# A change to a kernel

A Trainium2 kernel in Tile for eight cores. Each change is traced through the code before it is run; then its result is given, and at the end why.

## The inputs

From the reference program:

~~~python
kernel_name = 'mk_audio_tower_d1_tok_audfeat512_r4_164f15'
~~~

The reference program's inputs, by name, type and shape, before any split over the cores:

~~~text
x: bfloat16 [64, 512, 128]
L0_tok_W0: bfloat16 [128, 1024]
L0_tok_b0: bfloat16 [128]
L0_tok_pos0: bfloat16 [1, 127, 128]
L0_tok_W1: bfloat16 [128, 2048]
L0_tok_b1: bfloat16 [128]
L0_tok_pos1: bfloat16 [1, 63, 128]
L0_tok_W2: bfloat16 [128, 4096]
L0_tok_b2: bfloat16 [128]
L0_tok_pos2: bfloat16 [1, 31, 128]
L0_tok_scale_emb: bfloat16 [3, 128]
L0_attn_W_qkv: bfloat16 [128, 1536]
L0_attn_W_out: bfloat16 [512, 128]
L0_attn_b_out: bfloat16 [128]
L0_ffn_gate_w: bfloat16 [8, 128]
L0_ffn_gate_b: bfloat16 [8]
L0_ffn_sw1: bfloat16 [2, 512, 128]
L0_ffn_sb1: bfloat16 [2, 512]
L0_ffn_sw2: bfloat16 [2, 128, 512]
L0_ffn_sb2: bfloat16 [2, 128]
L0_ffn_rw1: bfloat16 [8, 512, 128]
L0_ffn_rb1: bfloat16 [8, 512]
L0_ffn_rw2: bfloat16 [8, 128, 512]
L0_ffn_rb2: bfloat16 [8, 128]
~~~

## The kernel

This version passes the check below.

~~~python
import numpy as np
import concourse.tile as tile
from concourse import mybir, bass
AX = ("core_a", "core_b", "hbm")
BF = mybir.dt.bfloat16
F32 = mybir.dt.float32
H16 = mybir.dt.float16
ALU = mybir.AluOpType
ACT = mybir.ActivationFunctionType
X = mybir.AxisListType.X
NT = 221
G = 4
GC = 2 * NT
SEG = [(0, 127, 4, 8), (127, 63, 8, 16), (190, 31, 16, 32)]
def input_shard_spec():
    return {"x": (AX, None, None)}
def kernel(tc, ins, outs):
    nc = tc.nc
    out = outs[0]
    PS = bass.MemoryType.PSUM
    from contextlib import ExitStack
    es = ExitStack()
    with es:
        cp = es.enter_context(tc.tile_pool(name="const", bufs=1))
        wk = es.enter_context(tc.tile_pool(name="work", bufs=2))
        zp = es.enter_context(tc.tile_pool(name="zp", bufs=4, space=PS))
        mp = es.enter_context(tc.tile_pool(name="mp", bufs=3, space=PS))
        rp = es.enter_context(tc.tile_pool(name="rp", bufs=1, space=PS))
        ident = nc.inline_tensor(np.eye(128, dtype=np.float32), name="ident_np")
        idb = cp.tile([128, 128], BF, name="idb")
        nc.gpsimd.dma_start(idb[:], ident[:])
        idh = cp.tile([128, 128], H16, name="idh")
        nc.vector.tensor_copy(idh[:], idb[:])
        mhalf = cp.tile([128, 4], F32, name="mhalf")
        nc.vector.memset(mhalf[:], -0.5)
        ones1 = cp.tile([1, 128], BF, name="ones1")
        nc.vector.memset(ones1[:], 1.0)
        xT = cp.tile([128, 1, 4096], BF, name="xT")
        WT = [cp.tile([128, 8 * 2 ** i, 128], BF, name=f"WT{i}") for i in range(3)]
        xf = ins["x"].rearrange("b t f -> (b t) f")
        nc.sync.dma_start_transpose(xT[:, :, 0:2048], xf[0:2048, :])
        for i in range(3):
            nc.sync.dma_start_transpose(WT[i][:], ins[f"L0_tok_W{i}"][:, :])
        xv = xT[:].rearrange("p o (b t) -> p (o b) t", t=512)
        posT = cp.tile([128, NT], F32, name="posT")
        for i, (o, n, s, T) in enumerate(SEG):
            pt = cp.tile([128, 128], BF, name=f"pt{i}")
            nc.gpsimd.dma_start(pt[:n, :], ins[f"L0_tok_pos{i}"][0, :, :])
            bs = cp.tile([128, 2], BF, name=f"bs{i}")
            nc.gpsimd.dma_start(bs[:, 0:1], ins[f"L0_tok_b{i}"][:].rearrange("(d o) -> d o", o=1))
            nc.gpsimd.dma_start(bs[:, 1:2], ins["L0_tok_scale_emb"][i, :].rearrange("(d o) -> d o", o=1))
            ps = mp.tile([128, 512], BF, name="mm")
            nc.tensor.transpose(ps[:, :n], pt[:n, :], idb[:n, :n])
            bsum = wk.tile([128, 1], F32, name="bsum")
            nc.vector.tensor_tensor(bsum[:], bs[:, 0:1], bs[:, 1:2], op=ALU.add)
            nc.vector.tensor_scalar(posT[:, o:o + n], ps[:, :n], bsum[:], None, op0=ALU.add)
        wqkv = cp.tile([128, 1536], BF, name="wqkv")
        nc.gpsimd.dma_start(wqkv[:], ins["L0_attn_W_qkv"][:, :])
        hT = cp.tile([128, 8, 256], H16, name="hT")
        nc.vector.memset(hT[:, :, NT:], 0.0)
        hTok = cp.tile([128, 8, 2, 128], H16, name="hTok")
        h2 = cp.tile([128, 8, 2, 128], F32, name="h2")
        fin = cp.tile([128, 8, 256], BF, name="fin")
        W1T = cp.tile([128, 10, 512], BF, name="W1T")
        W2T = cp.tile([128, 4, 10, 128], BF, name="W2T")
        b1T = cp.tile([128, 40], F32, name="b1T")
        gwT = cp.tile([128, 8], BF, name="gwT")
        gb = cp.tile([128, 8], BF, name="gb")
        sb2 = cp.tile([2, 128], BF, name="sb2")
        ones2 = cp.tile([2, 128], BF, name="ones2")
        rb2 = cp.tile([8, 128], BF, name="rb2")
        def load_ffn():
            nc.sync.dma_start_transpose(W1T[:, 0:2, :].rearrange("p e f -> p (e f)").unsqueeze(1), ins["L0_ffn_sw1"].rearrange("e f d -> (e f) d"))
            nc.sync.dma_start_transpose(W1T[:, 2:10, :].rearrange("p e f -> p (e f)").unsqueeze(1), ins["L0_ffn_rw1"].rearrange("e f d -> (e f) d"))
            nc.sync.dma_start_transpose(W2T[:, :, 0:2, :].rearrange("p c e d -> p c (e d)"), ins["L0_ffn_sw2"].rearrange("e d f -> (e d) f"))
            nc.sync.dma_start_transpose(W2T[:, :, 2:10, :].rearrange("p c e d -> p c (e d)"), ins["L0_ffn_rw2"].rearrange("e d f -> (e d) f"))
            b1n = cp.tile([40, 128], BF, name="b1n")
            nc.scalar.dma_start(b1n[0:8, :], ins["L0_ffn_sb1"].rearrange("e (c p) -> (e c) p", p=128))
            nc.scalar.dma_start(b1n[8:40, :], ins["L0_ffn_rb1"].rearrange("e (c p) -> (e c) p", p=128))
            ps = mp.tile([128, 512], BF, name="mm")
            nc.tensor.transpose(ps[:, :40], b1n[:], idb[:40, :40])
            nc.vector.tensor_copy(b1T[:], ps[:, :40])
            gwn = cp.tile([8, 128], BF, name="gwn")
            nc.scalar.dma_start(gwn[:], ins["L0_ffn_gate_w"][:, :])
            ps = mp.tile([128, 512], BF, name="mm")
            nc.tensor.transpose(ps[:, :8], gwn[:], idb[:8, :8])
            nc.vector.tensor_copy(gwT[:], ps[:, :8])
            nc.scalar.dma_start(gb[:], ins["L0_ffn_gate_b"].rearrange("(o d) -> o d", o=1).to_broadcast([128, 8]))
            nc.scalar.dma_start(sb2[:], ins["L0_ffn_sb2"][:, :])
            nc.vector.memset(ones2[:], 1.0)
            nc.scalar.dma_start(rb2[:], ins["L0_ffn_rb2"][:, :])
        def embed(H, step=4):
            for i, (o, n, s, T) in enumerate(SEG):
                ps = mp.tile([128, 512], F32, name="mm")
                for t in range(T):
                    nc.tensor.matmul(ps[:, :4 * n].rearrange("p (b n) -> p b n", b=4), WT[i][:, t, :],
                                     xv[:, 4 * H:4 * H + 4, t:t + s * (n - 1) + 1:s], start=t == 0, stop=t == T - 1)
                    if t % step == step - 1 and t < T - 1:
                        yield
                for g in range(2):
                    ov = hT[:, 4 * H + 2 * g:4 * H + 2 * g + 2, o:o + n]
                    iv = ps[:, 2 * g * n:2 * (g + 1) * n].rearrange("p (b n) -> p b n", b=2)
                    pv = posT[:, o:o + n].unsqueeze(1).to_broadcast([128, 2, n])
                    nc.vector.tensor_tensor(ov, iv, pv, op=ALU.add)
                yield
        def layernorm(src, dst, tag, n=4):
            st = wk.tile([128, 4, 6], F32, name="st" + tag)
            mv = wk.tile([128, 4, 2], F32, name="mv" + tag)
            for c in range(n):
                nc.vector.bn_stats(st[:, c, :], src[:, c, :])
            for c in range(n):
                nc.vector.bn_aggr(mv[:, c, :], st[:, c, :])
            rs = wk.tile([128, 4], F32, name="rs" + tag)
            nc.gpsimd.tensor_scalar(rs[:, :n], mv[:, :n, 1], 1e-5, None, op0=ALU.add)
            nc.gpsimd.tensor_tensor(rs[:, :n], rs[:, :n], mhalf[:, :n], op=ALU.pow)
            yield
            for c in range(n):
                nc.vector.tensor_scalar(dst[:, c, :], src[:, c, :], mv[:, c, 0:1], rs[:, c:c + 1], op0=ALU.subtract, op1=ALU.mult)
        def run(*gens):
            gens = [list_steps(x) for x in gens]
            pos = [0.0] * len(gens)
            live = [True] * len(gens)
            while any(live):
                k = min((i for i in range(len(gens)) if live[i]), key=lambda i: pos[i])
                try:
                    if len(gens[k]) > 2:
                        with tc.high_priority(offset=gens[k][2]):
                            next(gens[k][0])
                    else:
                        next(gens[k][0])
                    pos[k] += 1.0 / gens[k][1]
                except StopIteration:
                    live[k] = False
        def list_steps(x):
            return x
        def take(it, n):
            for _ in range(n):
                try:
                    yield next(it)
                except StopIteration:
                    return
        run((embed(0, 99), 3))
        wout = cp.tile([128, 4, 128], BF, name="wout")
        nc.gpsimd.dma_start(wout[:], ins["L0_attn_W_out"].rearrange("(c p) d -> p c d", p=128))
        bout = cp.tile([128, 128], BF, name="bout")
        nc.gpsimd.dma_start(bout[:], ins["L0_attn_b_out"].rearrange("(o d) -> o d", o=1).to_broadcast([128, 128]))
        NA = 4
        Abuf = [cp.tile([128, 8, 256], H16, name=f"A{i}") for i in range(NA)]
        for a in Abuf:
            nc.vector.memset(a[:], 0.0)
        k8 = np.arange(1, 9, dtype=np.float32)
        invk_np = nc.inline_tensor(np.tile(1.0 / k8, (128, 4)).astype(np.float32), name="invk_np")
        invk = cp.tile([128, 32], F32, name="invk")
        nc.gpsimd.dma_start(invk[:], invk_np[:])
        rst_np = nc.inline_tensor(np.tile((np.arange(8) != 0).astype(np.float32), (128, 4)), name="rst_np")
        rst = cp.tile([128, 32], F32, name="rst")
        nc.gpsimd.dma_start(rst[:], rst_np[:])
        def const(name, arr, dt):
            t = cp.tile(list(arr.shape), dt, name=name)
            src = nc.inline_tensor(np.ascontiguousarray(arr.astype(np.float32)), name=name + "_np")
            nc.gpsimd.dma_start(t[:], src[:])
            return t
        r128 = np.arange(128)
        tri = const("tri", r128[:, None] < r128[None, :], H16)
        iota16 = const("iota16", np.tile(np.arange(1, 17), (128, 1)), F32)
        hmask = const("hmask", -1.0 * ((r128[:, None] // 16) == (np.arange(512)[None, :] // 64)).reshape(128, 4, 128), F32)
        k16 = np.arange(16)
        invk16 = const("invk16", np.tile(1.0 / (k16 + 1), (128, 1)), F32)
        rst16 = const("rst16", np.tile(k16 != 0, (128, 1)), F32)
        ones128 = cp.tile([128, 128], H16, name="ones128")
        nc.vector.memset(ones128[:], 1.0)
        errA = cp.tile([128, 8, 16], F32, name="errA")
        errS = cp.tile([128, 8], F32, name="errS")
        c8b = [cp.tile([128, 2, 8, 8], F32, name=f"c8_{i}") for i in range(2)]
        ntb = [cp.tile([128, 2, 8], F32, name=f"nt_{i}") for i in range(2)]
        smb = [cp.tile([128, 2, 8], F32, name=f"sm8_{i}") for i in range(2)]
        Pzb = [cp.tile([128, 2, 4, 64], H16, name=f"Pz_{i}") for i in range(2)]
        for i in range(2):
            nc.gpsimd.memset(c8b[i][:], 0.0)
            nc.gpsimd.memset(ntb[i][:], -1.0)
            nc.gpsimd.memset(smb[i][:], 0.0)
            nc.gpsimd.memset(Pzb[i][:], 0.0)
        ebase = cp.tile([128, 32], F32, name="ebase")
        nc.gpsimd.memset(ebase[:], float(np.e))
        qkv = {}
        OTs = {}
        ATd = {}
        IM = (128, NT - 128)
        xnTs = {}
        lastT = [None]
        def tk(t, b0, nb):
            return t[:, b0:b0 + nb].rearrange("p b c d -> p (b c) d")
        def preA(g):
            hg = tk(hTok, 2 * g, 2)
            hTf = hT[:, 2 * g:2 * g + 2].rearrange("p b t -> p (b t)")
            if g == 0:
                pt = mp.tile([128, 512], H16, name="mm")
                for c in range(4):
                    nc.tensor.transpose(pt[:, c * 128:(c + 1) * 128], hTf[:, c * 128:(c + 1) * 128], idh[:])
                nc.scalar.copy(hg.rearrange("p c d -> p (c d)"), pt[:])
            else:
                nc.sync.dma_start_transpose(hg, hTf)
            yield
            xn = wk.tile([128, 4, 128], H16, name="xn")
            yield from layernorm(hg, xn[:], "1")
            nc.gpsimd.tensor_tensor(tk(h2, 2 * g, 2), hg, bout[:].unsqueeze(1).to_broadcast([128, 4, 128]), op=ALU.add)
            xnT = wk.tile([128, 512], H16, name="xnT")
            xnTs[g] = xnT
            if g == 0:
                pt = mp.tile([128, 512], H16, name="mm")
                for c in range(4):
                    nc.tensor.transpose(pt[:, c * 128:(c + 1) * 128], xn[:, c, :], idh[:])
                nc.scalar.copy(xnT[:], pt[:])
            else:
                for c in range(4):
                    lastT[0] = nc.sync.dma_start_transpose(xnT[:, c * 128:(c + 1) * 128].unsqueeze(1), xn[:, c, :])
            yield
        def preB(g):
            xnT = xnTs[g]
            qk = wk.tile([128, 8, GC], H16, name="qk")
            v = wk.tile([128, 2, 2, 512], H16, name="v")
            qkv[g] = (qk, v)
            work = [("q", c, 0) for c in (0, 4, 1, 5, 2, 6, 3, 7)] + [("v", b, jc) for b in range(2) for jc in range(2)]
            for i in range(0, 12, 2):
                for kind, c, jc in work[i:i + 2]:
                    ps = mp.tile([128, 512], F32, name="mm")
                    if kind == "q":
                        nc.tensor.matmul(ps[:, :GC].rearrange("p (b n) -> p b n", b=2), wqkv[:, c * 128:(c + 1) * 128], xnT[:].rearrange("p (b t) -> p b t", b=2)[:, :, :NT], start=True, stop=True)
                        nc.scalar.activation(qk[:, c, :], ps[:, :GC], ACT.Copy, scale=0.125 if c < 4 else 1.0)
                    else:
                        nc.tensor.matmul(ps[:IM[jc], :], xnT[:, c * 256 + jc * 128:c * 256 + jc * 128 + IM[jc]], wqkv[:, 1024:1536], start=True, stop=True)
                        nc.scalar.activation(v[:IM[jc], c, jc, :], ps[:IM[jc], :], ACT.Copy)
                yield
        def s1all():
            zs = {}
            def zmm(q):
                B, r = divmod(q, 4)
                it, quad = divmod(r, 2)
                g, b = divmod(B, 2)
                qk = qkv[g][0]
                im = IM[it]
                z = [zp.tile([128, 512], F32, name="z") for _ in range(2)]
                zs[q] = z
                for hp in range(2):
                    for par in range(2):
                        c = quad * 2 + hp
                        nc.tensor.matmul(z[par][:im, hp * NT:(hp + 1) * NT],
                                         qk[par * 64:par * 64 + 64, c, b * NT + it * 128:b * NT + it * 128 + im],
                                         qk[par * 64:par * 64 + 64, 4 + c, b * NT:(b + 1) * NT], start=True, stop=True)
            zmm(0)
            for q in range(32):
                B, r = divmod(q, 4)
                it, quad = divmod(r, 2)
                im = IM[it]
                A = Abuf[(2 * B + it) % NA]
                c8 = c8b[B % 2]
                nt = ntb[B % 2]
                sm8 = smb[B % 2]
                z = zs.pop(q)
                if q < 31:
                    zmm(q + 1)
                for par in range(2):
                    for hp in range(2):
                        nc.vector.max(c8[:im, it, quad * 4 + hp * 2 + par, :], z[par][:im, hp * NT:(hp + 1) * NT])
                q4 = slice(quad * 4, quad * 4 + 4)
                cs = wk.tile([128, 4, 8], F32, name="cs")
                csf = cs[:im].rearrange("p a b -> p (a b)")
                nc.vector.tensor_tensor_scan(csf, rst[:im], c8[:im, it, q4, :].rearrange("p a b -> p (a b)"), 0.0, op0=ALU.mult, op1=ALU.add)
                nc.vector.scalar_tensor_tensor(csf, csf, -1.0, invk[:im], op0=ALU.add, op1=ALU.mult)
                nc.vector.tensor_reduce(nt[:im, it, q4], cs[:im], axis=X, op=ALU.max, negate=True)
                yield
                for par in range(2):
                    for hp in range(2):
                        hh = quad * 4 + hp * 2 + par
                        nc.scalar.activation(A[:im, hh, :NT], z[par][:im, hp * NT:(hp + 1) * NT], ACT.Relu, bias=nt[:im, it, hh:hh + 1], accum_out=sm8[:im, it, hh:hh + 1])
                if quad == 1:
                    AT = wk.tile([128, 16, 128], H16, name="AT", bufs=4)
                    ir = 128 if it == 0 else 96
                    nc.sync.dma_start_transpose(AT[:, :, :ir], A[:ir].rearrange("p h j -> p (h j)"))
                    ATd.setdefault(B, []).append(AT)
                yield
        def s2(B):
            g, b = divmod(B, 2)
            qk, v = qkv[g]
            A2 = [Abuf[(2 * B + it) % NA] for it in range(2)]
            c8 = c8b[B % 2]
            nt = ntb[B % 2]
            Pz = Pzb[B % 2]
            fl = wk.tile([128, 2, 8], H16, name="fl")
            nc.vector.tensor_scalar(fl[:], smb[B % 2][:], 1.0001, None, op0=ALU.is_gt)
            pr_ = rp.tile([128, 512], F32, name="mm")
            nc.tensor.matmul(pr_[:, 0:8], tri[:], fl[:, 0, :], start=True, stop=True)
            nc.tensor.matmul(pr_[:, 8:16], tri[:], fl[:, 1, :], start=True, stop=False)
            nc.tensor.matmul(pr_[:, 8:16], ones128[:], fl[:, 0, :], start=False, stop=True)
            yield
            sid = errA[:, B]
            nc.vector.scalar_tensor_tensor(sid, pr_[:, 0:16], 1.0, fl[:].rearrange("p a b -> p (a b)"), op0=ALU.add, op1=ALU.mult)
            diag = Pz[:].rearrange("p i b x -> p (i b) x")
            dg = bass.AP(diag.tensor, diag.offset, [diag.ap[0], [64, 8], [48, 2], [1, 16]])
            Pc = wk.tile([128, 16, 16], H16, name="Pc")
            nc.vector.tensor_tensor(Pc[:], iota16[:].unsqueeze(1).to_broadcast([128, 16, 16]), sid.unsqueeze(2).to_broadcast([128, 16, 16]), op=ALU.is_equal)
            nc.gpsimd.tensor_copy(dg, Pc[:].rearrange("p (a b) x -> p a b x", b=2))
            yield
            pT = rp.tile([128, 512], H16, name="mm")
            for it in range(2):
                nc.tensor.transpose(pT[:, it * 128:(it + 1) * 128], Pc[:, it * 8:(it + 1) * 8, :].rearrange("p h x -> p (h x)"), idh[:])
            yield
            PT = wk.tile([128, 256], H16, name="PT")
            nc.scalar.copy(PT[:], pT[:, :256])
            R = rp.tile([128, 512], F32, name="mm")
            for it in range(2):
                for par in range(2):
                    for blk in range(4):
                        nc.tensor.matmul(R[blk * 32:blk * 32 + 32, :NT], Pz[:IM[it], it, blk, par * 32:par * 32 + 32], A2[it][:IM[it], blk * 2 + par, :NT],
                                         start=(it == 0 and par == 0), stop=(it == 1 and par == 1), skip_group_check=True, tile_position=(0, blk * 32))
            yield
            c16 = wk.tile([128, 16], F32, name="c16")
            z2 = wk.tile([128, NT], F32, name="z2")
            nc.vector.max(c16[:, 0:8], R[:, :NT])
            nc.vector.match_replace(z2[:], c16[:, 0:8], R[:, :NT], -1e30)
            nc.vector.max(c16[:, 8:16], z2[:])
            yield
            cs2 = wk.tile([128, 16], F32, name="cs2")
            nc.vector.tensor_tensor_scan(cs2[:], rst16[:], c16[:], 0.0, op0=ALU.mult, op1=ALU.add)
            nc.vector.scalar_tensor_tensor(cs2[:], cs2[:], -1.0, invk16[:], op0=ALU.add, op1=ALU.mult)
            delta = wk.tile([128, 1], F32, name="delta")
            nc.vector.tensor_reduce(delta[:], cs2[:], axis=X, op=ALU.max)
            nc.vector.tensor_scalar(delta[:], delta[:], 0.0, None, op0=ALU.max)
            nc.gpsimd.tensor_tensor(errS[:, B:B + 1], c16[:, 15:16], delta[:], op=ALU.subtract)
            Rm = wk.tile([128, 256], H16, name="Rm")
            nc.vector.tensor_scalar(Rm[:, :NT], R[:, :NT], delta[:], None, op0=ALU.min)
            yield
            pR = rp.tile([128, 512], H16, name="mm")
            for jc in range(2):
                nc.tensor.transpose(pR[:IM[jc], jc * 128:(jc + 1) * 128], Rm[:, jc * 128:jc * 128 + IM[jc]], idh[:])
            yield
            RT = wk.tile([128, 256], H16, name="RT")
            nc.scalar.copy(RT[:, :128], pR[:, :128])
            nc.scalar.copy(RT[:IM[1], 128:], pR[:IM[1], 128:256])
            yield
            pO = rp.tile([128, 512], F32, name="mm")
            for jc in range(2):
                for blk in range(4):
                    nc.tensor.matmul(pO[blk * 32:blk * 32 + 32, :128], RT[:IM[jc], jc * 128 + blk * 32:jc * 128 + blk * 32 + 32], v[:IM[jc], b, jc, blk * 128:(blk + 1) * 128],
                                     start=jc == 0, stop=jc == 1, skip_group_check=True, tile_position=(0, blk * 32))
            yield
            Ou = wk.tile([128, 128], F32, name="Ou")
            nc.scalar.copy(Ou[:], pO[:, :128])
            Oc = wk.tile([128, 4, 128], H16, name="Oc")
            nc.gpsimd.tensor_tensor(Oc[:], Ou[:].unsqueeze(1).to_broadcast([128, 4, 128]), hmask[:], op=ALU.mult)
            yield
            ATs = ATd[B]
            OT = wk.tile([128, 4, NT], H16, name="OT")
            for p2 in range(2):
                ps = mp.tile([128, 512], F32, name="mm")
                for pp in range(2):
                    pr = p2 * 2 + pp
                    nc.tensor.matmul(ps[:, pp * NT:(pp + 1) * NT], Oc[:, pr, :], PT[:, :NT], start=True, stop=False, skip_group_check=True)
                    for it in range(2):
                        im = IM[it]
                        for jc in range(2):
                            jn = IM[jc]
                            for par in range(2):
                                h = pr * 2 + par
                                nc.tensor.matmul(ps[par * 64:par * 64 + 64, pp * NT + it * 128:pp * NT + it * 128 + im],
                                                 v[:jn, b, jc, h * 64:(h + 1) * 64], ATs[it][:jn, h * 2 + jc, :im],
                                                 start=False, stop=jc == 1, skip_group_check=True)
                yield
                nc.vector.tensor_copy(OT[:, p2 * 2:p2 * 2 + 2, :], ps[:, :2 * NT].rearrange("p (a n) -> p a n", a=2))
            ps = mp.tile([128, 512], F32, name="mm")
            outproj(ps, OT)
            yield
            for c in range(2):
                nc.vector.tensor_tensor(h2[:IM[c], B, c], ps[:IM[c], c * 128:(c + 1) * 128], h2[:IM[c], B, c], op=ALU.add)
        def outproj(ps, OT):
            for c in range(2):
                for k in range(4):
                    nc.tensor.matmul(ps[:IM[c], c * 128:(c + 1) * 128], OT[:, k, c * 128:c * 128 + IM[c]], wout[:, k, :], start=k == 0, stop=k == 3)
        heads = {}
        def head(key, src, nb):
            nC = 2 * nb
            xn = wk.tile([128, 4, 128], H16, name="xn2")
            yield from layernorm(src, xn[:], "2", nC)
            yield
            pt = mp.tile([128, 512], H16, name="mm")
            for c in range(nC):
                nc.tensor.transpose(pt[:, c * 128:(c + 1) * 128], xn[:, c, :], idh[:])
            yield
            xT2 = wk.tile([128, 512], H16, name="xT2")
            nc.vector.tensor_copy(xT2[:, :nC * 128], pt[:, :nC * 128])
            yield
            pg = mp.tile([128, 512], F32, name="mm")
            for c in range(nC):
                nc.tensor.matmul(pg[:, c * 8:(c + 1) * 8], xT2[:, c * 128:(c + 1) * 128], gwT[:], start=True, stop=True)
            yield
            lg = wk.tile([128, nC, 8], F32, name="lg" + str(nb))
            nc.vector.tensor_tensor(lg[:], pg[:, :nC * 8].rearrange("p (c e) -> p c e", e=8), gb[:].unsqueeze(1).to_broadcast([128, nC, 8]), op=ALU.add)
            m8 = wk.tile([128, nC, 8], F32, name="m8" + str(nb))
            for c in range(nC):
                nc.vector.max(m8[:, c, :], lg[:, c, :])
            ex = wk.tile([128, nC, 8], F32, name="ex" + str(nb))
            nc.vector.tensor_tensor(ex[:], lg[:], m8[:, :, 0:1].to_broadcast([128, nC, 8]), op=ALU.subtract)
            nc.scalar.activation(ex[:], ex[:], ACT.Tanh, scale=0.5)
            yield
            den = wk.tile([128, nC, 8], F32, name="den" + str(nb))
            nc.vector.tensor_scalar(den[:], ex[:], -1.0, 1.0, op0=ALU.mult, op1=ALU.add)
            nc.vector.reciprocal(den[:], den[:])
            nc.vector.scalar_tensor_tensor(ex[:], ex[:], 1.0, den[:], op0=ALU.add, op1=ALU.mult)
            sm = wk.tile([128, nC], F32, name="sm" + str(nb))
            nc.vector.tensor_reduce(sm[:], ex[:], axis=X, op=ALU.add)
            nc.vector.reciprocal(sm[:], sm[:])
            mk = wk.tile([128, nC, 8], F32, name="mk" + str(nb))
            nc.vector.tensor_tensor(mk[:], lg[:], m8[:, :, 1:2].to_broadcast([128, nC, 8]), op=ALU.is_ge)
            nc.vector.tensor_tensor(ex[:], ex[:], mk[:], op=ALU.mult)
            cwt = wk.tile([128, nC, 8], F32, name="cwt" + str(nb))
            nc.vector.tensor_tensor(cwt[:], ex[:], sm[:].unsqueeze(2).to_broadcast([128, nC, 8]), op=ALU.mult)
            cwb = wk.tile([128, nC, 8], BF, name="cwb" + str(nb))
            nc.vector.tensor_copy(cwb[:], cwt[:])
            yield
            pcw = mp.tile([128, 512], BF, name="mm")
            for c in range(nC):
                nc.tensor.transpose(pcw[:8, c * 128:(c + 1) * 128], cwb[:, c, :], idb[:])
            yield
            cwT = wk.tile([8, 512], BF, name="cwT")
            nc.vector.tensor_copy(cwT[:, :nC * 128], pcw[:8, :nC * 128])
            heads[key] = (xT2, cwt, cwT)
            yield
        def body(key, h2g, fing, nb, wide=False):
            xT2, cwt, cwT = heads[key]
            nC = 2 * nb
            xv2 = xT2[:, :nb * 256].rearrange("p (b t) -> p b t", b=nb)[:, :, :NT]
            acc = wk.tile([128, 4, 128], F32, name="acc")
            hrs = {}
            pend = []
            def w1(e, half):
                if half == 0:
                    hrs[e] = wk.tile([128, 4, GC], H16, name="hr", bufs=3)
                hr = hrs[e]
                for c in (2 * half, 2 * half + 1):
                    ps = (zp if wide else mp).tile([128, 512], F32, name="z" if wide else "mm")
                    nc.tensor.matmul(ps[:, :nb * NT].rearrange("p (b n) -> p b n", b=nb), W1T[:, e, c * 128:(c + 1) * 128], xv2, start=True, stop=True)
                    nc.scalar.activation(hr[:, c, :nb * NT], ps[:, :nb * NT], ACT.Gelu, bias=b1T[:, e * 4 + c:e * 4 + c + 1])
            def w2(ps, es_, cs):
                for c in cs:
                    cm = IM[c % 2]
                    o = ps[:cm, c * 128:(c + 1) * 128]
                    first = True
                    if es_[0] == 0:
                        nc.tensor.matmul(o, ones2[:, :cm], sb2[:], start=True, stop=False)
                        nc.tensor.matmul(o, cwT[:, c * 128:c * 128 + cm], rb2[:], start=False, stop=False)
                        first = False
                    for ee in es_:
                        for k in range(4):
                            nc.tensor.matmul(o, hrs[ee][:, k, c // 2 * NT + c % 2 * 128:c // 2 * NT + c % 2 * 128 + cm], W2T[:, k, ee, :], start=first, stop=(ee == es_[-1] and k == 3))
                            first = False
            def comb(ps, e):
                if e == 1:
                    pv = ps[:].rearrange("p (b c d) -> p b c d", c=2, d=128)
                    av = acc[:].rearrange("p (b c) d -> p b c d", c=2)
                    hv = h2g.rearrange("p (b c) d -> p b c d", c=2)
                    for c in range(2):
                        nc.vector.tensor_tensor(av[:IM[c], :nb, c], pv[:IM[c], :nb, c], hv[:IM[c], :, c], op=ALU.add)
                else:
                    for c in range(nC):
                        cm = IM[c % 2]
                        dst = acc[:cm, c, :] if e < 9 else fing[:cm, c // 2, c % 2 * 128:c % 2 * 128 + 128]
                        nc.vector.scalar_tensor_tensor(dst, ps[:cm, c * 128:(c + 1) * 128], cwt[:cm, c, e - 2:e - 1], acc[:cm, c, :], op0=ALU.mult, op1=ALU.add)
            ps = None
            for e in range(11):
                if ps is not None:
                    comb(ps, e - 2)
                    ps = None
                if e < 10:
                    w1(e, 0)
                    yield
                    w1(e, 1)
                if e >= 2:
                    ps = mp.tile([128, 512], F32, name="mm")
                    w2(ps, [0, 1] if e == 2 else [e - 1], range(nC))
                yield
            comb(ps, 9)
        nc.gpsimd.memset(fin[:, :, 128:], 0.0)
        run((preA(0), 3))
        run((preB(0), 7))
        nc.sync.dma_start_transpose(xT[:, :, 2048:], xf[2048:, :])
        E1 = embed(1)
        def drain(gen):
            for _ in gen:
                pass
        def slow():
            invf = wk.tile([128, 224], F32, name="invf", bufs=1)
            inv_np = nc.inline_tensor(np.tile(1.0 / np.arange(1, 225), (128, 1)).astype(np.float32), name="invf_np")
            nc.sync.dma_start(invf[:], inv_np[:])
            with tc.For_i(0, G, 1) as gi:
                hg = hTok[:, bass.ds(gi * 2, 2)].rearrange("p b c d -> p (b c) d")
                h2g = h2[:, bass.ds(gi * 2, 2)].rearrange("p b c d -> p (b c) d")
                fing = fin[:, bass.ds(gi * 2, 2)]
                xn = wk.tile([128, 4, 128], H16, name="xn")
                drain(layernorm(hg, xn[:], "1"))
                nc.gpsimd.tensor_tensor(h2g, hg, bout[:].unsqueeze(1).to_broadcast([128, 4, 128]), op=ALU.add)
                xnT = wk.tile([128, 512], H16, name="xnT")
                pt = mp.tile([128, 512], H16, name="mm")
                for c in range(4):
                    nc.tensor.transpose(pt[:, c * 128:(c + 1) * 128], xn[:, c, :], idh[:])
                nc.scalar.copy(xnT[:], pt[:])
                xnTs["s"] = xnT
                drain(preB("s"))
                qk, v = qkv["s"]
                for b in range(2):
                    OT = wk.tile([128, 4, NT], H16, name="OT")
                    ATs = []
                    for it in range(2):
                        im = IM[it]
                        zc = wk.tile([128, 8, 256], F32, name="zc", tag="every")
                        cf = wk.tile([128, 8, 256], F32, name="cf", tag="every")
                        zz = []
                        for quad in range(2):
                            z = [zp.tile([128, 512], F32, name="z") for _ in range(2)]
                            zz.append(z)
                            for hp in range(2):
                                for par in range(2):
                                    c = quad * 2 + hp
                                    nc.tensor.matmul(z[par][:im, hp * NT:(hp + 1) * NT],
                                                     qk[par * 64:par * 64 + 64, c, b * NT + it * 128:b * NT + it * 128 + im],
                                                     qk[par * 64:par * 64 + 64, 4 + c, b * NT:(b + 1) * NT], start=True, stop=True)
                            for hp in range(2):
                                for par in range(2):
                                    nc.scalar.copy(zc[:im, quad * 4 + hp * 2 + par, :NT], z[par][:im, hp * NT:(hp + 1) * NT])
                        with tc.For_i(0, 28, 1) as r:
                            for h in range(8):
                                m = wk.tile([128, 8], F32, name="m8s")
                                nc.vector.max(m[:im], zc[:im, h, :NT])
                                nc.vector.match_replace(zc[:im, h, :NT], m[:im], zc[:im, h, :NT], -1e30)
                                nc.vector.tensor_copy(cf[:im, h, bass.ds(r * 8, 8)], m[:im])
                        ntf = wk.tile([128, 8], F32, name="ntf")
                        for h in range(8):
                            nc.vector.tensor_tensor_scan(cf[:im, h, :224], ones128[:im, 0:1].to_broadcast([im, 224]), cf[:im, h, :224], 0.0, op0=ALU.mult, op1=ALU.add)
                            nc.vector.scalar_tensor_tensor(cf[:im, h, :224], cf[:im, h, :224], -1.0, invf[:im], op0=ALU.add, op1=ALU.mult)
                        nc.vector.tensor_reduce(ntf[:im], cf[:im, :, :224], axis=X, op=ALU.max, negate=True)
                        A = Abuf[it]
                        for h in range(8):
                            nc.scalar.activation(A[:im, h, :NT], zz[h // 4][h % 2][:im, (h % 4) // 2 * NT:((h % 4) // 2 + 1) * NT], ACT.Relu, bias=ntf[:im, h:h + 1])
                        AT = wk.tile([128, 16, 128], H16, name="AT", bufs=4)
                        ATs.append(AT)
                        for q in range(4):
                            pt = mp.tile([128, 512], H16, name="mm")
                            for j in range(4):
                                hj = q * 4 + j
                                nc.tensor.transpose(pt[:, j * 128:j * 128 + im], A[:im, hj // 2, hj % 2 * 128:hj % 2 * 128 + 128], idh[:im, :im])
                            nc.vector.tensor_copy(AT[:, q * 4:q * 4 + 4, :im], pt[:].rearrange("p (a i) -> p a i", a=4)[:, :, :im])
                    for p2 in range(2):
                        ps = mp.tile([128, 512], F32, name="mm")
                        for pp in range(2):
                            pr = p2 * 2 + pp
                            for it in range(2):
                                im = IM[it]
                                for jc in range(2):
                                    jn = IM[jc]
                                    for par in range(2):
                                        h = pr * 2 + par
                                        nc.tensor.matmul(ps[par * 64:par * 64 + 64, pp * NT + it * 128:pp * NT + it * 128 + im],
                                                         v[:jn, b, jc, h * 64:(h + 1) * 64], ATs[it][:jn, h * 2 + jc, :im],
                                                         start=jc == 0, stop=jc == 1, skip_group_check=True)
                        nc.vector.tensor_copy(OT[:, p2 * 2:p2 * 2 + 2, :], ps[:, :2 * NT].rearrange("p (a n) -> p a n", a=2))
                    ps = mp.tile([128, 512], F32, name="mm")
                    outproj(ps, OT)
                    for c in range(2):
                        nc.vector.tensor_tensor(h2g[:IM[c], 2 * b + c], ps[:IM[c], c * 128:(c + 1) * 128], h2g[:IM[c], 2 * b + c], op=ALU.add)
                drain(head("s", h2g, 2))
                drain(body("s", h2g, fing, 2, True))
        if True:
            S1 = s1all()
            U = [(0, 2), (2, 2), (4, 2), (6, 1), (7, 1)]
            F = {}
            def hd(u):
                b0, nb = U[u]
                yield from head(u, tk(h2, b0, nb), nb)
                F[u] = body(u, tk(h2, b0, nb), fin[:, b0:b0 + nb], nb, u >= 3)
            def chain(*gens):
                for x in gens:
                    yield from x() if callable(x) else x
            for k in range(9):
                jobs = []
                if k < 8:
                    jobs.append((take(S1, 8), 8))
                if k >= 1:
                    jobs.append((s2(k - 1), 15))
                if k == 0:
                    def late():
                        for _ in range(4):
                            yield
                        yield from preA(1)
                    jobs.append((late(), 7))
                if k <= 1:
                    jobs.append((take(E1, 7 + 99 * k), 7))
                if k % 2 == 0 and 2 <= k <= 4:
                    jobs.append((preA((k + 2) // 2), 3))
                if k % 2 == 1 and k < 7:
                    jobs.append((preB((k + 1) // 2), 9))
                if k in (3, 5, 7):
                    f = (k - 3) // 2
                    jobs.append((chain(hd(f), lambda f=f: take(F[f], 8 if k == 7 else 5)), 17 if k == 7 else 14))
                if k in (4, 6):
                    jobs.append((take(F[(k - 4) // 2], 11), 11))
                if k in (5, 7):
                    jobs.append((F[(k - 5) // 2], 7))
                if k == 8:
                    jobs.append((F[2], 14))
                    jobs.append((chain(hd(3), lambda: take(F[3], 3)), 14))
                run(*jobs)
                if k == 0:
                    with tc.issue_after(lastT[0].ins):
                        load_ffn()
            run((hd(4), 9), (F[3], 18))
            run((F[4], 21))
        eb = wk.tile([128, 2], F32, name="eb")
        nc.vector.tensor_reduce(eb[:, 0:1], errA[:].rearrange("p a b -> p (a b)"), axis=X, op=ALU.max)
        nc.vector.tensor_scalar(eb[:, 0:1], eb[:, 0:1], 16.5, None, op0=ALU.is_gt)
        nc.vector.tensor_reduce(eb[:, 1:2], errS[:], axis=X, op=ALU.max)
        ebh = wk.tile([128, 1], H16, name="ebh")
        nc.vector.scalar_tensor_tensor(ebh[:], eb[:, 1:2], 0.0, eb[:, 0:1], op0=ALU.is_gt, op1=ALU.max)
        pe_ = mp.tile([128, 512], F32, name="mm")
        nc.tensor.matmul(pe_[:, 0:1], ones128[:], ebh[:], start=True, stop=True)
        nc.vector.tensor_copy(fin[96:128, 7, 128:129], pe_[96:128, 0:1])
        ov = out.rearrange("(r b) t d -> r (b t) d", r=8)
        def publish(u):
            b0, nb = U[u]
            every = wk.tile([128, 8, nb * 256], BF, name=f"every{nb}", tag="every")
            with tc.collective(replica_groups=[list(range(8))], shared_outs=[every[:]], sems=1) as cc:
                inc = cc.remote_dma_broadcast_einops(every[:], fin[:, b0:b0 + nb].rearrange("p b f -> p (b f)"), remote_sem=cc.sems[0], repeat="R p f -> S p R f")
                cc.wait_inc(cc.sems[0], inc, acquire=[every[:]])
            for c in range(2 * nb):
                cm = IM[c % 2]
                r0 = (b0 + c // 2) * NT + c % 2 * 128
                nc.sync.dma_start(ov[:, r0:r0 + cm, :].rearrange("r p d -> p r d"), every[:cm, :, c * 128:(c + 1) * 128])
            return every
        for u in range(len(U)):
            every = publish(u)
        fmax = wk.tile([128, 1], F32, name="fmax")
        nc.vector.tensor_reduce(fmax[96:128], every[96:128, :, 128], axis=X, op=ALU.max)
        ei = wk.tile([128, 1], mybir.dt.int32, name="ei")
        nc.vector.tensor_copy(ei[96:128], fmax[96:128])
        flag = nc.values_load(ei[96:97, 0:1], min_val=0, max_val=128)
        with tc.If(flag > 0):
            slow()
            for u in range(len(U)):
                publish(u)
~~~

## The check

Each version is built for the chip and then run in the instruction-level simulator with its race detector on. The run must end, and the outputs must be finite and agree with the reference within bounds. A version can fail by a data race, a semaphore race, a deadlock, NaN or inf, wrong values, a read of memory that it has not written, or a refusal by the build. The simulator fills memory that was never written with NaN and refuses most reads of bytes that still belong to an earlier tile. Tile gives a tile its slot at its first write; tiles of one tag take their slots in the order in which the code first writes them, while other ready work may be reordered; a deadlock over slots is found when the kernel is built.

## Change 1, to the kernel above

~~~diff
--- before.py
+++ after.py
@@ -23,8 +23,8 @@
     with es:
         cp = es.enter_context(tc.tile_pool(name="const", bufs=1))
         wk = es.enter_context(tc.tile_pool(name="work", bufs=2))
-        zp = es.enter_context(tc.tile_pool(name="zp", bufs=4, space=PS))
-        mp = es.enter_context(tc.tile_pool(name="mp", bufs=3, space=PS))
+        zp = es.enter_context(tc.tile_pool(name="zp", bufs=3, space=PS))
+        mp = es.enter_context(tc.tile_pool(name="mp", bufs=4, space=PS))
         rp = es.enter_context(tc.tile_pool(name="rp", bufs=1, space=PS))
         ident = nc.inline_tensor(np.eye(128, dtype=np.float32), name="ident_np")
         idb = cp.tile([128, 128], BF, name="idb")
@@ -513,16 +513,17 @@
                         im = IM[it]
                         zc = wk.tile([128, 8, 256], F32, name="zc", tag="every")
                         cf = wk.tile([128, 8, 256], F32, name="cf", tag="every")
-                        zz = []
-                        for quad in range(2):
+                        def zquad(quad):
                             z = [zp.tile([128, 512], F32, name="z") for _ in range(2)]
-                            zz.append(z)
                             for hp in range(2):
                                 for par in range(2):
                                     c = quad * 2 + hp
                                     nc.tensor.matmul(z[par][:im, hp * NT:(hp + 1) * NT],
                                                      qk[par * 64:par * 64 + 64, c, b * NT + it * 128:b * NT + it * 128 + im],
                                                      qk[par * 64:par * 64 + 64, 4 + c, b * NT:(b + 1) * NT], start=True, stop=True)
+                            return z
+                        for quad in range(2):
+                            z = zquad(quad)
                             for hp in range(2):
                                 for par in range(2):
                                     nc.scalar.copy(zc[:im, quad * 4 + hp * 2 + par, :NT], z[par][:im, hp * NT:(hp + 1) * NT])
@@ -538,8 +539,11 @@
                             nc.vector.scalar_tensor_tensor(cf[:im, h, :224], cf[:im, h, :224], -1.0, invf[:im], op0=ALU.add, op1=ALU.mult)
                         nc.vector.tensor_reduce(ntf[:im], cf[:im, :, :224], axis=X, op=ALU.max, negate=True)
                         A = Abuf[it]
-                        for h in range(8):
-                            nc.scalar.activation(A[:im, h, :NT], zz[h // 4][h % 2][:im, (h % 4) // 2 * NT:((h % 4) // 2 + 1) * NT], ACT.Relu, bias=ntf[:im, h:h + 1])
+                        for quad in range(2):
+                            z = zquad(quad)
+                            for h in range(4):
+                                hh = quad * 4 + h
+                                nc.scalar.activation(A[:im, hh, :NT], z[h % 2][:im, h // 2 * NT:(h // 2 + 1) * NT], ACT.Relu, bias=ntf[:im, hh:hh + 1])
                         AT = wk.tile([128, 16, 128], H16, name="AT", bufs=4)
                         ATs.append(AT)
                         for q in range(4):
~~~

### Trace

**Step 1, the hunks.**
- Hunk 1: pool `zp` (tag "z") goes from 4 to 3 PSUM slots. Pool `mp` (tag "mm") goes from 3 to 4. `rp` stays at 1.
- Hunk 2: in `slow()`, the list `zz` goes. A local function `zquad(quad)` makes two "z" tiles, issues four matmuls from `qk` and returns the pair. The first loop calls it and copies to `zc`.
- Hunk 3: after `ntf`, the Relu loop over eight heads becomes two quads. Each calls `zquad(quad)` again, then runs four activations into `A[:im, hh, :NT]`.

**Step 2, PSUM space.** A "z" tile is 512 fp32, which is 2 KiB or one bank. The "mm" tiles are 512 columns of F32, BF or H16, each padded to one bank. The sum is 3 + 4 + 1 = 8 banks, and PSUM has eight. It fits exactly. No SBUF pool grows.

**Step 3, can `s1all` run on three slots?** Two pairs are traced before the first is read: `zmm(0)` ahead of the loop, then at q=0 `if q < 31: zmm(q + 1)` before any `nc.vector.max`. Call the tiles t0, t1 (q=0) and t2, t3 (q=1).
- t0, t1 and t2 take slots 0, 1 and 2 at their first matmuls.
- t3 finds no free slot, so its first matmul must follow the release of t0 or t1.
- The readers of t0 are the maxes and the Relu activations of q=0, both traced later than t3's first write.

The question is whether those readers need t3. The maxes read `z[par]`, popped from `zs` for q=0, and write `c8`. The scan, the fused op and the reduce use `cs`, `rst`, `invk` and `nt`. The Relu reads z and `nt`, and writes `A` and `sm8`. None of them names t3, or any tile first written after it under tag "z". A blocked matmul does not hold back other ready work, so the DVE and ACT instructions of q=0 are ordered first, t0 is released, and t3 gets its slot. The cost is lost overlap, with no cycle.

**Step 4, a middle trip and the last.** At q=7 (B=1), `zmm(8)` makes t16 and t17, with t14 and t15 live. t16 needs the third slot, freed by the Relus of q=6. t17 needs t14 or t15, whose Relus write `Abuf[(2*1+1)%4]`, buffer 3. Could that write wait for something behind t17?
- Buffer 3 at B=1 was only memset before.
- At B=2, `A` is buffer 0, read by the B=0 `dma_start_transpose` and by the `R` matmuls of `s2(0)`. Those are traced in k=1, and B=2 is traced in k=2.
- `c8b`, `ntb` and `smb` of parity 0 are read by `s2(0)`, again one k earlier.

`s2` allocates from `rp` and `mp`, never from "z". It reads the AT tiles, which have four slots for two batches, so B=2's tiles reuse those of B=0, last read in k=1. No path returns to t17. At q=31 there is no further `zmm`, and t62 and t63 drain.

**Step 5, does `zmm(q+1)` wait on a blocked `preB`?** `zmm(8)` reads `qkv[1]`, written from "mm" tiles whose only reader is a ScalarE activation right behind the matmul. Those need no z slot. The trace order of generators is untouched, so every `qk` byte is written before the same read as before. `mp` having one more slot only loosens its waits. The tile held open by `embed` across yields is freed by its own adds.

**Step 6, row tiles and banks.** With four slots in rotation, a bank always received the same `par`. With three, slot 0 may hold t0 (par 0, rows 0-63) and later t3 (par 1, rows 64-127). The Trainium skill's PSUM page says that two TensorE writes from different row tiles into one bank at once collide. Do t0's and t3's matmuls overlap? t3's first write follows the release of the old tile, hence the ACT reads of that tile, and those waited for its matmuls to complete. So the two row tiles are separated by a completed read. Within a z tile, both `hp` matmuls use one `par`. Meanwhile z[0] and z[1] are both live, so their banks differ.

The second `start=True` in a bank (hp=1) clears bits only, and hp=0's data stays. Nothing accumulates there later.

DVE against ACT on one z bank: the Relu takes `nt`, which follows all four maxes through `c8`, the scan and the reduce.

**Step 7, wide `body`.** `w1` takes one z tile per c, with a Gelu directly behind it. For U=3 and U=4 this starts in k=8, after S1 is exhausted (8 batches × 8 yields = 64 = 32 × 2). Three slots suffice, since each tile has one reader that needs only `hr`. `hr` has three buffers and its lifetimes are unchanged. `w2` for e-1 reads earlier `hr` tiles and writes an "mm" tile.

**Step 8, `slow()`, first quads.** `zquad(0)` makes two tiles, which four `nc.scalar.copy` read. `zquad(1)` takes the third slot, then one freed by those copies. All of these are in the same block before `tc.For_i(0, 28, 1)`. No z tile now crosses the inner loop. `im`, `b`, `it` and `qk` are read by the closure during the iteration that defined it, so late binding cannot pick up wrong values.

**Step 9, `slow()`, recomputed quads.** `zc` has been overwritten by `match_replace`, but `zquad` reads `qk`, which nobody writes after `preB("s")`. `qk` is one tile per outer iteration and is already read for b=1 after inner loops, so it is still live.

Indices: old h=6 gave zz[1][0], columns (6%4)//2 = 1 → NT:2NT. New quad=1, h=2 gives z[0], columns 1·NT:2NT, hh=6. Old h=3 gave zz[0][1], column block 1. New quad=0, h=3 gives z[1], block 1, hh=3. They match, bias `ntf[:im, hh:hh+1]` included. All eight heads of `A` are written before the transposes. The second quad's second tile waits for the first quad's Relus, traced ahead of it.

**Step 10, operand rules.** Matmuls still write one bank in fp32: hp=1 ends at column 442, under 512. ScalarE reads PSUM and writes SBUF. The name `z` inside `zquad` is local and returned, and the tag is explicit through `name="z"`. No reference to `zz` remains in the printed lines.

**Step 11, weighing.** The riskiest new access is t3's first write at q=0, into a slot whose readers are traced later. It is closed by `z = zs.pop(q)`: the maxes and Relus use only the popped pair, so they proceed and free it. The bank's change of row tile is closed by the same release. Nothing found leads to a cycle, a race or a changed value. The forecast is a pass, with a small remaining doubt about slot deadlock.

Verdict before the run: it passes the check (chance of passing: 90 in 100).

### Result

The version passed the check.

## Why change 1 passed

A near version deadlocked:

~~~text
concourse.bass_interp.DeadlockException: Deadlock detected!
Tile z_4122 (needed by I-4124, InstMatmult from kernel.py::523) is waiting for a slot of tag 'z' (without tag= or offset=, a tile's tag is its name) of pool 'zp' (bufs=3); all of that tag's slots are held by z_4111, z_4112, z_4121.
If the tiles on a line above must be live at the same time, raise bufs= for their tag or give some of them another tag.
Core 0, ins I-4126, InstMatmult from kernel.py::523 deadlocked waiting for instruction I-4124, InstMatmult from kernel.py::523 to start in instruction I-4126
[cut]
~~~

From that version to this one:

~~~diff
--- before.py
+++ after.py
@@ -514,8 +514,6 @@
                         zc = wk.tile([128, 8, 256], F32, name="zc", tag="every")
                         cf = wk.tile([128, 8, 256], F32, name="cf", tag="every")
-                        zz = []
-                        for quad in range(2):
+                        def zquad(quad):
                             z = [zp.tile([128, 512], F32, name="z") for _ in range(2)]
-                            zz.append(z)
                             for hp in range(2):
                                 for par in range(2):
@@ -524,4 +522,7 @@
                                                      qk[par * 64:par * 64 + 64, c, b * NT + it * 128:b * NT + it * 128 + im],
                                                      qk[par * 64:par * 64 + 64, 4 + c, b * NT:(b + 1) * NT], start=True, stop=True)
+                            return z
+                        for quad in range(2):
+                            z = zquad(quad)
                             for hp in range(2):
                                 for par in range(2):
@@ -539,6 +540,9 @@
                         nc.vector.tensor_reduce(ntf[:im], cf[:im, :, :224], axis=X, op=ALU.max, negate=True)
                         A = Abuf[it]
-                        for h in range(8):
-                            nc.scalar.activation(A[:im, h, :NT], zz[h // 4][h % 2][:im, (h % 4) // 2 * NT:((h % 4) // 2 + 1) * NT], ACT.Relu, bias=ntf[:im, h:h + 1])
+                        for quad in range(2):
+                            z = zquad(quad)
+                            for h in range(4):
+                                hh = quad * 4 + h
+                                nc.scalar.activation(A[:im, hh, :NT], z[h % 2][:im, h // 2 * NT:(h // 2 + 1) * NT], ACT.Relu, bias=ntf[:im, hh:hh + 1])
                         AT = wk.tile([128, 16, 128], H16, name="AT", bufs=4)
                         ATs.append(AT)
~~~

The riskiest place is `slow()`, where three "z" slots serve two quads of two tiles. In the near version, `zz.append(z)` kept all four tiles alive until the Relu loop read `zz[h // 4][h % 2]`. That loop needs `ntf`, and `ntf` is computed from all eight heads of `zc`. The last four heads come from quad 1's tiles.

The fourth tile could start only after a release. Every release waited for a Relu, and every Relu waited for `ntf`, which needed the fourth tile. The message shows this: `z_4122` waits for a slot of tag 'z' with `bufs=3`, held by `z_4111`, `z_4112` and `z_4121`. Likely these are quad 0's pair and the first tile of quad 1.

In the passing version a tile's last reader is the `nc.scalar.copy` of its own quad, or in the second phase the Relu of its own quad. `z = zquad(quad)` after `nc.vector.tensor_reduce(ntf[:im], ...)` makes fresh products from `qk`, so no z tile crosses the sort loop. At most two tiles must be live together.

`s1all` also fits: the readers of pair q take only `zs.pop(q)` and never need the second tile of pair q+1. The deciding rule, that a slot is freed only after its tile's last access, comes from the message and the stated slot rules.

The trace in hindsight. The forecast was right. Step 8 decided it: "No z tile now crosses the inner loop", with step 9 showing that `qk` is still intact and the head indices match. Step 11 ranks the `s1all` lookahead as the riskiest access, while the near version broke in `slow()`; that is a matter of ranking. Step 4 has two false details, neither of which changes its conclusion. `s2` binds `c8` and `nt` but never reads them, so of the three buffers named it reads only `smb`; `c8b` and `ntb` are read in `s1all` alone. The `dma_start_transpose` of B=0 is traced in k=0, and only the `R` matmuls of `s2(0)` are traced in k=1. Recounted: 3 + 4 + 1 = 8 banks, 2·221 = 442 columns, 32·2 = 64 yields, old head 6 at column block 1. Steps 3 and 4 rest on the stated rule that other ready work may be reordered. The pass settles the slot doubt for the build. It settles nothing about the chip on step 6's change of row tile in a bank.

To carry over. When a pool loses a slot, find every group of tiles whose last reader depends on a value computed from the whole group. Check that the group fits the new count, or compute the products again, as `zquad` does, so that no tile's last reader needs a later tile of the group.
